# A change to a kernel

A Trainium2 kernel in raw Bass. Each change is traced through the code before it is run; then its result is given, and at the end why.

## The inputs

From the reference program:

~~~python
kernel_name = 'mk_cond_seq_d4_seqx_r4_7ec04a'
~~~

The reference program's inputs, by name, type and shape:

~~~text
x: float32 [4, 512, 256]
condB_gatescore: float32 [4]
itok_B_0_15: int32 [4]
itok_B_0_7: int32 [4]
itok_B_34_63: int32 [4]
fside_Bx16xSxS_0: float32 [4, 16, 512, 512]
mask_Bx1xSxS_bk0: bool [4, 1, 512, 512]
L0_cond_Wq: float32 [256, 256]
L0_cond_bq: float32 [256]
L0_cond_Wk: float32 [256, 256]
L0_cond_bk: float32 [256]
L0_cond_Wv: float32 [256, 256]
L0_cond_bv: float32 [256]
L0_cond_Wo: float32 [256, 256]
L0_cond_bo: float32 [256]
L0_cond_W1: float32 [256, 1024]
L0_cond_b1: float32 [1024]
L0_cond_W2: float32 [1024, 256]
L0_cond_b2: float32 [256]
L0_cond_gamma1: float32 [256]
L0_cond_beta1: float32 [256]
L0_cond_gamma2: float32 [256]
L0_cond_beta2: float32 [256]
L1_cond_down_W: float32 [64, 256]
L1_cond_down_b: float32 [64]
L1_cond_up_W: float32 [256, 64]
L1_cond_up_b: float32 [256]
L1_cond_expert_W: float32 [16, 64, 64]
L1_cond_expert_b: float32 [16, 64]
L1_cond_domain_emb: float32 [16, 64]
L1_cond_ln_gamma: float32 [256]
L1_cond_ln_beta: float32 [256]
L2_cond_Wi: float32 [8, 256, 1024]
L2_cond_bi: float32 [8, 1024]
L2_cond_Wo: float32 [8, 1024, 256]
L2_cond_bo: float32 [8, 256]
L2_cond_gamma: float32 [8, 256]
L2_cond_beta: float32 [8, 256]
L3_cond_W_ada: float32 [256, 512]
L3_cond_b_ada: float32 [512]
L3_cond_Wq: float32 [256, 256]
L3_cond_bq: float32 [256]
L3_cond_Wk: float32 [256, 256]
L3_cond_bk: float32 [256]
L3_cond_Wv: float32 [256, 256]
L3_cond_bv: float32 [256]
L3_cond_Wo: float32 [256, 256]
L3_cond_bo: float32 [256]
L3_cond_W1: float32 [256, 1024]
L3_cond_b1: float32 [1024]
L3_cond_W2: float32 [1024, 256]
L3_cond_b2: float32 [256]
L3_cond_g2: float32 [256]
L3_cond_beta2: float32 [256]
~~~

## The kernel

This version passes the check below. Parts that the changes do not touch are left out, as marked.

~~~python
from contextlib import ExitStack
import concourse.bass as bass
from concourse import mybir
P = 128
B, S, D, F = 4, 512, 256, 1024
H, DH = 16, 16
NT = S // P
ND = D // P
NF = F // P
A = 64
E16, E8 = 16, 8
GH = 4
NG = H // GH
HH = H // 2
UNITS = H * NT
QUADS = UNITS // GH
PT_RING = 8
ROW_RING = 16
BIAS_RING = 6
NEG = -1e30
PARTS_Q = 5
PARTS_K = 3
STACK = [(0, 2, 0, 0), (2, 3, 1, 0), (5, 3, 2, 0)]
ALU = mybir.AluOpType
ACT = mybir.ActivationFunctionType
AX_X = mybir.AxisListType.X
F32 = mybir.dt.float32
BF16 = mybir.dt.bfloat16
I32 = mybir.dt.int32
U8 = mybir.dt.uint8
TWO_PI = 6.283185307179586
PI_HI = 6.28125
PI_MID = round((TWO_PI - PI_HI) * 2 ** 23) / 2 ** 23
PI_LO = TWO_PI - PI_HI - PI_MID
PI_LIMIT = 3.1415925
ROUND = 12582912.0
RSQRT_MAGIC = 1597463007.0
ATTENTIONS = [(0, 0), (1, 0), (2, 0), (0, 1), (3, 0), (1, 1), (2, 1), (3, 1)]
ATT = {sl: a for a, sl in enumerate(ATTENTIONS)}
ALL_UNITS = UNITS * len(ATTENTIONS)
BIASED = {a: n for n, a in enumerate(a for a, (_, l) in enumerate(ATTENTIONS) if l == 1)}
TURN_LAG = 2
ACT_LAG = 3
VEC_LAG = 3
SUM_AT = 9
VALUES_AT = 7 + 2
SPREAD_AT = 13
SPREAD_COPY_AT = 14
NORM_AT = 15
EVENTS = []
SLOTS = 4
RSQRT_STEPS = 4 + 3 * 3
def at(tick, engine, step, *args):
    EVENTS.append((tick, engine, step, args))
def plan_norm(t, s, k):
    for i in range(2):
        at(t + i, "v", "stats", s, k, i)
    for i in range(RSQRT_STEPS):
        at(t + 2 + i // SLOTS, f"v{i % SLOTS}", "rsqrt", s, k, i)
    for i in range(2):
        if k in (3, 4, 5):
            at(t + 3 + i, "v", "apply", s, k, i)
            at(t + 5 + i, "v", "apply_late", s, k, i)
        else:
            at(t + 5, "v", "apply", s, k, i)
    if k == 1:
        at(t + 6, "p", "res_l0", s)
    if k == 6:
        at(t + 6, "p", "res_l3", s)
def plan_turn(t, s, k):
    at(t, "pe", "turn_tokens", s, k)
    at(t + 1, "v", "feature_half", s, k)
    at(t + 1, "a", "feature_half", s, k)
def plan_qkv(t, s, l):
    for c in range(2):
        for i in (2 * c, 2 * c + 1):
            u = t + 6 * c
            at(u, "pe", "qk", s, l, i)
            at(u + 1, "a", "hi", s, l, i)
            at(u + 2, "v", "rest", s, l, i)
            at(u + 3, "a", "mid", s, l, i)
            at(u + 4, "v", "lo", s, l, i)
    at(t + 1, "pe", "v", s, l, 0)
    at(t + 2, "v", "v", s, l, 0)
    at(t + 3, "pe", "v", s, l, 1)
    at(t + 4, "v", "v", s, l, 1)
def plan_ffn(t, s, f):
    for j, (dt, da) in enumerate(zip((0, 0, 1, 3, 3, 6, 6, 6), (1, 1, 4, 4, 4, 7, 7, 7))):
        at(t + dt, "pe", "hidden", s, f, j)
        at(t + da, "a", "gelu", s, f, j)
    for i in range(NT):
        at(t + 9 + i, "pe", "ff_out", s, f, i)
    at(t + 11, "v", "ff_add", s, f, 0)
    at(t + 13, "v", "ff_add", s, f, 1)
def plan_out(t, s, l):
    for i in range(2):
        at(t + i, "pe", "project", s, l, i)
        at(t + i + 1, "v", "residual", s, l, i)
def qkv0(t, s):
    plan_turn(t, s, 0)
    plan_qkv(t + 3, s, 0)
def block0(t, s):
    plan_turn(t, s, 1)
    plan_ffn(t + 3, s, 0)
    t += 17
    at(t, "pe", "turn_expert", s)
    plan_turn(t, s, 2)
    at(t + 1, "v", "expert", s)
    at(t + 3, "pe", "down", s)
    at(t + 3, "a", "down", s)
    at(t + 5, "pe", "expert", s)
    at(t + 5, "a", "expert", s)
    at(t + 6, "pe", "up", s)
    at(t + 6, "v", "up_add", s, 0)
    at(t + 7, "v", "up_add", s, 1)
def block2(t, s):
    plan_turn(t, s, 3)
    at(t + 1, "p", "res_l2", s)
    plan_ffn(t + 3, s, 1)
def qkv3(t, s):
    plan_turn(t, s, 4)
    plan_qkv(t + 3, s, 1)
def block3(t, s):
    plan_turn(t, s, 5)
    plan_ffn(t + 3, s, 2)
    at(t + 17, "a", "store", s)
def norm(k):
    return lambda t, s: plan_norm(t, s, k)
STACKS_AT = [(-6, 5)] + [(-28, 4)] * 2 + [(-7, 4)] + [(-28, 4)] * 3 + [(-7, 4)]
BESIDE = [
    [(0, norm(0), 1), (6, qkv0, 1), (24, norm(0), 2)],
    [(11, qkv0, 2), (12, norm(1), 0), (23, block0, 0), (48, norm(3), 0), (55, block2, 0), (72, norm(4), 0)],
    [(21, block0, 1), (15, norm(1), 1), (22, norm(5), 0), (46, qkv3, 0), (47, norm(3), 1), (58, block2, 1),
     (54, norm(0), 3), (76, norm(4), 1)],
    [(15, qkv0, 3), (19, norm(1), 2), (27, block0, 2), (28, norm(5), 1), (52, norm(3), 2)],
    [(11, qkv3, 1), (12, norm(6), 0), (23, block2, 2), (40, block3, 0), (41, norm(4), 2), (48, norm(5), 2)],
    [(11, qkv3, 2), (12, norm(1), 3), (23, block0, 3), (48, norm(3), 3)],
    [(11, block2, 3), (12, norm(6), 1), (28, block3, 1), (29, norm(4), 3), (36, norm(5), 3), (45, qkv3, 3)],
    [(11, norm(6), 2), (17, block3, 2)],
    [(11, norm(6), 3), (17, block3, 3)],
]
OUTPUT_AT = [None, 8, 8, 12, 8, 8, 8, 8, 8]
for _a, (_s, _l) in enumerate(ATTENTIONS):
    for _c, _t in enumerate(STACKS_AT[_a]):
        at(UNITS * _a + _t, "a", "stack", _s, _l, _c)
plan_norm(-20, 0, 0)
at(-14, "v", "setup_scale")
qkv0(-14, 0)
at(10, "v", "setup_angles")
at(10, "a", "setup_sin")
at(20, "v", "setup_silu")
at(21, "pe", "setup")
at(22, "v", "setup_weights")
for _a, _stages in enumerate(BESIDE):
    if _a:
        plan_out(UNITS * _a + OUTPUT_AT[_a], *ATTENTIONS[_a - 1])
    for _t, _plan, _s in _stages:
        _plan(UNITS * _a + _t, _s)
LAST = max(e[0] for e in EVENTS)
FIRST = min(e[0] for e in EVENTS)
def dense_steps(engine):
    steps = {}
    for t, e, step, args in EVENTS:
        if e == engine:
            steps.setdefault(t, []).append((step, args))
    return steps
def order(engine, step, key):
    found = sorted(((t, n, key(args)) for n, (t, e, st, args) in enumerate(EVENTS) if e == engine and st == step),
                   key=lambda x: x[:2])
    out = {}
    for _, _, k in found:
        out.setdefault(k, len(out))
    return out
TURN = order("pe", "turn_tokens", lambda a: a)
NTH = {(s, k): sum(1 for x in TURN if x[1] == k and TURN[x] < n) for (s, k), n in TURN.items()}
FFN = order("pe", "hidden", lambda a: a[:2])
QKV = order("pe", "qk", lambda a: a[:2])
OUTP = order("pe", "project", lambda a: a[:2])
QKV_BEFORE = {sf: sum(1 for t, e, st, a in EVENTS if e == "pe" and st == "qk" and a[2] == 0 and t < t0)
              for t0, sf in sorted((t, a[:2]) for t, e, st, a in EVENTS if e == "pe" and st == "hidden" and a[2] == 0)}
D2 = order("pe", "down", lambda a: a[0])
assert QKV == ATT and OUTP == ATT and all(D2[s] == s for s in range(B))
_gelus = {t for t, e, st, a in EVENTS if st == "gelu"}
ON_ACT = [U % 2 == 1 and not {U + ACT_LAG - 1, U + ACT_LAG - 2} & _gelus for U in range(ALL_UNITS)]
COPIES_A = [sum(ON_ACT[:U]) for U in range(ALL_UNITS + 1)]
LOADS_A = 12
LOADS_B = 9 + 2 * 7 + 6 + 3 + 4 + 1
EXPERT_LOADS = 3
ROW_LOADS = 5
BIAS_PAIRS = UNITS // 2 * len(BIASED)
def build(nc, T, out):
    with ExitStack() as ctx:
        def sb(name, shape, dt=F32):
            return ctx.enter_context(nc.sbuf_tensor(name, shape, dt))
        def sem(name):
            return ctx.enter_context(nc.semaphore(name))
        ident = sb("ident", [P, P])
        causal = sb("causal", [P, P], BF16)
        identb = sb("identb", [P, P], BF16)
        wq = [sb(f"wq{l}", [P, ND, D]) for l in range(2)]
        wk = [sb(f"wk{l}", [P, ND, D]) for l in range(2)]
        wv = [sb(f"wv{l}", [P, ND, D]) for l in range(2)]
        wo = [sb(f"wo{l}", [P, NG, D]) for l in range(2)]
        bqk = [sb(f"bqk{l}", [P, 4]) for l in range(2)]
        bv = [sb(f"bv{l}", [P, D]) for l in range(2)]
        bo = [sb(f"bo{l}", [P, D]) for l in range(2)]
        b2 = [sb(f"b2_{l}", [P, D]) for l in range(2)]
        b1 = [sb(f"b1_{l}", [P, NF]) for l in range(3)]
        norm_w = [sb(f"norm_w{l}", [P, 4]) for l in range(3)]
        w1 = sb("w1", [P, ND, F])
        w2 = sb("w2", [P, NF, D])
        down_t = sb("down_t", [P, ND, A])
        up_t = sb("up_t", [A + 1, D])
        down_b = sb("down_b", [A, 1])
        ln1 = sb("ln1", [P, 2, D])
        exp_w = sb("exp_w", [A, A])
        exp_wt = sb("exp_wt", [A, A])
        exp_b = sb("exp_b", [A, 3])
        l2row = sb("l2row", [P, 3, D])
        ada = sb("ada", [P, 2 * D])
        gate = sb("gate", [P, B])
        idx = sb("idx", [1, 2 * B], I32)
        xy = [sb(f"xy{i}", [P, NT, D]) for i in range(B)]
        x1 = sb("x1", [P, NT, D])
        h = sb("h", [P, NT, D])
        hT = sb("hT", [P, ND, S])
        qs = sb("qs", [P, H, S], BF16)
        ks = sb("ks", [P, H, S], BF16)
        va = [sb(f"va{i}", [P, NT, H, 32]) for i in range(2)]
        pT = sb("pT", [P, PT_RING, NT, P])
        gT = sb("gT", [P, NF, S])
        bias = sb("bias", [P, BIAS_RING, 2, S])
        prob = sb("prob", [P, 3, S])
        mrow = sb("mrow", [P, ROW_RING])
        rsum = sb("rsum", [P, ROW_RING])
        rinv = sb("rinv", [P, 2 * GH])
        rwide = sb("rwide", [P, 2, P])
        negmask = sb("negmask", [P, NT, S], BF16)
        maskraw = sb("maskraw", [P, 2, S], U8)
        spread = sb("spread", [P, 2 * P])
        ctxn = sb("ctxn", [P, NG, S])
        parts = [gT[:, 0:3, :].rearrange("p n t -> p (n t)").bitcast(BF16)[:, 3 * S * i:3 * S * (i + 1)]
                 .rearrange("p (n t) -> p n t", t=S) for i in range(2)]
        rest = [gT[:, 6 + i, :] for i in range(2)]
        aT = gT[0:A, 0, :]
        eT = sb("eT", [A + 1, S])
        stats = sb("stats", [P, NT, 6])
        mv = sb("mv", [P, NT, 2])
        rstd = sb("rstd", [P, NT])
        nwt = sb("nwt", [P, 3, NT])
        scratch = bias[:].rearrange("p r h k -> p (r h) k")
        w_ada = scratch[:, 0:2, :]
        b_ada = scratch[0:B, 2, :]
        ada4 = scratch[0:B, 3, :]
        down_raw = scratch[0:A, 4, 0:D]
        up_raw = scratch[:, 4, D:D + ND * A].rearrange("p (c a) -> p c a", a=A)
        sin_t = scratch[:, 5, 0:96].rearrange("p (n b) -> p n b", b=B)
        tok_i = scratch[:, 5, 96:96 + B].bitcast(I32)
        freq = scratch[:, 5, 104:105]
        q_dram = nc.dram_tensor("q_parts", (H, PARTS_Q, DH, S), BF16).ap()
        k_dram = nc.dram_tensor("k_parts", (H, PARTS_K, DH, S), BF16).ap()
        ada_dram = nc.dram_tensor("ada_rows", (B, 2 * D), F32).ap()
        bank = [ctx.enter_context(nc.psum_tensor(f"bank{i}", [P, S], F32)) for i in range(8)]
        score_bank, turn_bank, ctx_bank, dense_bank = bank[0:2], bank[2:4], bank[4], bank[5:8]
        load_a = sem("load_a")
        load_b = sem("load_b")
        consts = sem("consts")
        setup_v = sem("setup_v")
        setup_p = sem("setup_p")
        setup_a = sem("setup_a")
        setup_t = sem("setup_t")
        ada_out = sem("ada_out")
        x_in = [sem(f"x_in{s}") for s in range(B)]
        expert_in = sem("expert_in")
        rows_in = sem("rows_in")
        mask_in = [sem(f"mask_in{i}") for i in range(2)]
        mask_neg = sem("mask_neg")
        w1_in = sem("w1_in")
        w2_in = sem("w2_in")
        bias_in = [sem(f"bias_in{i}") for i in range(BIAS_RING)]
        masked = sem("masked")
        tok = [sem(f"tok{k}") for k in range(6)]
        t_psum = sem("t_psum")
        hT_a = sem("hT_a")
        hT_v = sem("hT_v")
        qk_psum = sem("qk_psum")
        v_psum = sem("v_psum")
        hi_done = sem("hi_done")
        rest_done = sem("rest_done")
        mid_done = sem("mid_done")
        lo_done = sem("lo_done")
        parts_out = [sem(f"parts_out{i}") for i in range(4)]
        stack_in = [sem(f"stack_in{i}") for i in range(2)]
        v_done = sem("v_done")
        s_psum = sem("s_psum")
        max_done = sem("max_done")
        p_done = sem("p_done")
        pt_psum = sem("pt_psum")
        pt_a = sem("pt_a")
        pt_v = sem("pt_v")
        inv_done = sem("inv_done")
        ctx_psum = sem("ctx_psum")
        spread_psum = sem("spread_psum")
        spread_done = sem("spread_done")
        ctx_norm = sem("ctx_norm")
        wo_psum = sem("wo_psum")
        wo_done = sem("wo_done")
        f1_psum = sem("f1_psum")
        g_done = sem("g_done")
        f2_psum = sem("f2_psum")
        ff_done = sem("ff_done")
        res_pool = sem("res_pool")
        ad_psum = sem("ad_psum")
        ad_act = sem("ad_act")
        ad_wt = sem("ad_wt")
        up_done = sem("up_done")
        vec = sem("vec")
        stored = sem("stored")
        ctx.enter_context(nc.allow_non_contiguous_dma(reason="vectors of a few hundred elements, features on the partitions"))
        block = ctx.enter_context(nc.Block())
        def unit(U):
            a, u = divmod(U, UNITS)
            l = ATTENTIONS[a][1]
            g, t, j = u // (NT * GH), u // GH % NT, u % GH
            return a, l, g, t, j, GH * g + j, (t + 1) * P if l == 0 else S
        def bias_pair(U):
            return (BIASED[U // UNITS] * UNITS + U % UNITS) // 2
        def prob_of(U):
            _, l, _, _, j, _, n = unit(U)
            return prob[:, U % 3, 0:n] if l == 0 else bias[:, bias_pair(U) % BIAS_RING, U % 2, :]
        def res_count(s, layer):
            name, n = {0: ("res_l0", 2), 2: ("res_l2", 1), 3: ("res_l3", 1)}[layer]
            total = 0
            for _, _, step, args in sorted((t, i, st, a) for i, (t, e, st, a) in enumerate(EVENTS)
                                           if e == "p" and st.startswith("res")):
                total += 2 if step == "res_l0" else 1
                if step == name and args[0] == s:
                    return total
        def load_bias(eng, n):
            a = [x for x in BIASED if BIASED[x] == n // (UNITS // 2)][0]
            _, _, _, t, _, hd, _ = unit(UNITS * a + n % (UNITS // 2) * 2)
            src = T["fside_Bx16xSxS_0"][ATTENTIONS[a][0], hd:hd + 2, t * P:(t + 1) * P, :]
            eng.dma_start(bias[:, n % BIAS_RING, :, :], src.rearrange("h p k -> p h k")).then_inc(bias_in[n % BIAS_RING], 16)
        @block.sync
        def _(sp):
# ... lines 346 to 359 left out
            def weights(n, w1_src, w2_src):
                if n:
                    sp.wait_ge(f1_psum, NF * n)
                sp.dma_start(w1[:], w1_src.rearrange("(c p) n -> p c n", p=P)).then_inc(w1_in, 16)
                if n:
                    sp.wait_ge(f2_psum, 2 * n)
                sp.dma_start(w2[:], w2_src.rearrange("(c p) n -> p c n", p=P)).then_inc(w2_in, 16)
            def parts_to_dram(s, l):
                a = ATT[s, l]
                for i in range(4):
                    c, is_k = i // 2, i % 2
                    hs = slice(c * HH, (c + 1) * HH)
                    if a:
                        sp.wait_ge(stack_in[c], 96 * a)
                    sp.wait_ge(lo_done, 4 * a + i + 1)
                    dram, n = (k_dram, PARTS_K) if is_k else (q_dram, PARTS_Q)
                    for j in range(n):
                        sp.dma_start(dram[hs, j].rearrange("h d t -> h (d t)"),
                                     parts[i % 2][:, j % 3, :]).then_inc(parts_out[i], 16)
            def expert(s):
                if s:
                    sp.wait_ge(ad_act, 2 * s)
                e16 = sp.value_load(idx[0:1, s:s + 1], min_val=0, max_val=E16 - 1)
                sp.dma_start(exp_w[:], T["L1_cond_expert_W"][bass.ds(e16, 1)].rearrange("a o i -> (a o) i")).then_inc(expert_in, 16)
                sp.dma_start(exp_b[:, 0:1], T["L1_cond_expert_b"][bass.ds(e16, 1)].rearrange("a o -> o a")).then_inc(expert_in, 16)
                sp.dma_start(exp_b[:, 1:2], T["L1_cond_domain_emb"][bass.ds(e16, 1)].rearrange("a o -> o a")).then_inc(expert_in, 16)
            def rows(s):
                if s:
                    sp.wait_ge(hT_a, TURN[s - 1, 4] + 1)
                    sp.wait_ge(hT_v, TURN[s - 1, 4] + 1)
                else:
                    sp.wait_ge(ada_out, 16)
                e8 = sp.value_load(idx[0:1, B + s:B + s + 1], min_val=0, max_val=E8 - 1)
                sp.dma_start(b1[1][:], T["L2_cond_bi"][bass.ds(e8, 1)].rearrange("a (j p) -> p (a j)", p=P)).then_inc(rows_in, 16)
                for j, name in enumerate(["L2_cond_bo", "L2_cond_gamma", "L2_cond_beta"]):
                    sp.dma_start(l2row[:, j, :], T[name][bass.ds(e8, 1)].rearrange("a d -> (a d)").partition_broadcast(P)).then_inc(rows_in, 16)
                sp.dma_start(ada[:], ada_dram[s].partition_broadcast(P)).then_inc(rows_in, 16)
            def layer_0(s):
                weights(FFN[s, 0], T["L0_cond_W1"], T["L0_cond_W2"])
            def layer_2(s):
                e8 = sp.value_load(idx[0:1, B + s:B + s + 1], min_val=0, max_val=E8 - 1)
                weights(FFN[s, 1], T["L2_cond_Wi"][bass.ds(e8, 1)].rearrange("a d f -> (a d) f"),
                        T["L2_cond_Wo"][bass.ds(e8, 1)].rearrange("a d f -> (a d) f"))
            def layer_3(s):
                weights(FFN[s, 2], T["L3_cond_W1"], T["L3_cond_W2"])
# ... lines 405 to 437 left out
        def _(pool):
            n_const = [0]
            def const(ins):
                n_const[0] += 1
                ins.then_inc(consts, 1)
                pool.wait_ge(consts, n_const[0])
# ... lines 444 to 449 left out
            def late(dst, src):
                pool.dma_start(dst, src).then_inc(load_b, 16)
# ... lines 452 to 469 left out
            late(gate[:], T["condB_gatescore"].partition_broadcast(P))
            for l, name in enumerate(["L0", "L3"]):
                wo_rows = T[f"{name}_cond_Wo"].rearrange("(g j r) n -> j r g n", g=NG, j=GH)
                for j in range(GH):
# ... lines 474 to 500 left out
            def res(ins):
                pooled[0] += 1
                ins.then_inc(res_pool, 1)
                pool.wait_ge(res_pool, pooled[0])
            def res_l0(s):
                pool.wait_ge(tok[1], NT * NTH[s, 1] + NT)
                res(pool.tensor_tensor(x1[:], x1[:], xy[s][:], ALU.subtract))
                res(pool.tensor_tensor(x1[:], x1[:], b2[0][:].unsqueeze(1).broadcast_to([P, NT, D]), ALU.add))
            def res_l2(s):
                pool.wait_ge(rows_in, 16 * ROW_LOADS * (s + 1))
                pool.wait_ge(t_psum, TURN[s, 3] + 1)
                res(pool.tensor_tensor(xy[s][:], xy[s][:], l2row[:, 0:1, :].broadcast_to([P, NT, D]), ALU.add))
            def res_l3(s):
                pool.wait_ge(tok[5], NT * NTH[s, 5] + NT)
                res(pool.tensor_tensor(xy[s][:], xy[s][:], b2[1][:].unsqueeze(1).broadcast_to([P, NT, D]), ALU.add))
            def mask_load(m):
                pool.dma_start(maskraw[:, m % 2, :],
                               T["mask_Bx1xSxS_bk0"][m // NT, 0, m % NT * P:(m % NT + 1) * P, :]).then_inc(mask_in[m % 2], 16)
            def mask_term(m):
                pool.wait_ge(mask_in[m % 2], 16 * (m // 2 + 1))
                pool.tensor_scalar(negmask[:, m % NT, :], maskraw[:, m % 2, :], NEG, None, ALU.mult).then_inc(mask_neg, 1)
                pool.wait_ge(mask_neg, m + 1)
                if m + 2 < NT * B:
                    mask_load(m + 2)
            def mask_pair(n, t):
                pool.wait_ge(bias_in[n % BIAS_RING], 16 * (n // BIAS_RING + 1))
                b_n = bias[:, n % BIAS_RING, :, :]
                pool.tensor_tensor(b_n, b_n, negmask[:, t:t + 1, :].broadcast_to([P, 2, S]), ALU.add).then_inc(masked, 1)
                pool.wait_ge(masked, n + 1)
# ... lines 530 to 532 left out
            for U in range(FIRST, LAST + 1):
                V = U + MASK_AHEAD
# ... lines 535 to 542 left out
        def _(act):
            def exponentials(U):
                a, l, g, t, j, hd, n = unit(U)
                act.wait_ge(max_done, U + 1)
                if l == 0:
                    if U >= 3:
                        act.wait_ge(pt_psum, U - 2)
                    act.activation(prob_of(U), score_bank[U % 2][:, 0:n], ACT.Exp, bias=mrow[:, U % ROW_RING:U % ROW_RING + 1],
                                   accum_out=rsum[:, U % ROW_RING:U % ROW_RING + 1]).then_inc(p_done, 1)
                else:
                    act.activation(prob_of(U), prob_of(U), ACT.Exp, scale=-1.0, bias=mrow[:, U % ROW_RING:U % ROW_RING + 1],
                                   accum_out=rsum[:, U % ROW_RING:U % ROW_RING + 1]).then_inc(p_done, 1)
            def copy(U):
                a, l, g, t, j, hd, n = unit(U)
                act.wait_ge(pt_psum, U + 1)
                if U >= PT_RING:
                    act.wait_ge(ctx_psum, (U - PT_RING) // GH + 1)
                act.activation(pT[:, U % PT_RING, 0:n // P, :],
                               turn_bank[U % 2][:, 0:n].rearrange("p (k q) -> p k q", q=P),
                               ACT.Identity).then_inc(pt_a, 1)
            def spread_copy(p):
                act.wait_ge(spread_psum, p + 1)
                if p:
                    act.wait_ge(ctx_norm, p)
                act.activation(spread[:], ctx_bank[:, 2 * P:4 * P], ACT.Identity).then_inc(spread_done, 1)
            def stack(s, l, c):
                a, hs = ATT[s, l], slice(c * HH, (c + 1) * HH)
                act.wait_ge(parts_out[2 * c], 16 * PARTS_Q * (a + 1))
                act.wait_ge(parts_out[2 * c + 1], 16 * PARTS_K * (a + 1))
                if a:
                    act.wait_ge(s_psum, UNITS * (a - 1) + UNITS // 2 * (c + 1))
                for r, k, q0, k0 in STACK:
                    rows = slice(r * DH, (r + k) * DH)
                    act.dma_start(qs[rows, hs, :],
                                  q_dram[hs, q0:q0 + k].rearrange("h p d t -> (p d) h t")).then_inc(stack_in[c], 16)
                    act.dma_start(ks[rows, hs, :],
                                  k_dram[hs, k0:k0 + k].rearrange("h p d t -> (p d) h t")).then_inc(stack_in[c], 16)
            def feature_half(s, k):
                act.wait_ge(t_psum, TURN[s, k] + 1)
                w = {0: 0, 1: 1, 5: 2}.get(k)
                if w is None:
                    act.activation(hT[:, 0, :], dense_bank[0][:], ACT.Identity).then_inc(hT_a, 1)
                else:
                    act.activation(hT[:, 0, :], dense_bank[0][:], ACT.Identity, scale=norm_w[w][:, 0:1],
                                   bias=norm_w[w][:, 2:3]).then_inc(hT_a, 1)
            def hi(s, l, i):
                a = ATT[s, l]
                act.wait_ge(qk_psum, 4 * a + i + 1)
                n = PARTS_K if i % 2 else PARTS_Q
                if i >= 2:
                    act.wait_ge(parts_out[i - 2], 16 * n * (a + 1))
                elif a:
                    act.wait_ge(parts_out[i + 2], 16 * n * a)
                act.activation(parts[i % 2][:, 0, :], dense_bank[QK_BANK[i]][:], ACT.Identity,
                               bias=bqk[l][:, i:i + 1]).then_inc(hi_done, 1)
            def mid(s, l, i):
                act.wait_ge(rest_done, 4 * ATT[s, l] + i + 1)
                act.activation(parts[i % 2][:, 1, :], rest[i % 2], ACT.Identity).then_inc(mid_done, 1)
            def gelu(s, f, j):
                n = FFN[s, f]
                if j == 0:
                    for i in (2, 3):
                        act.wait_ge(parts_out[i], 16 * (PARTS_K if i % 2 else PARTS_Q) * QKV_BEFORE[s, f])
                if f == 1 and j == 0:
                    act.wait_ge(rows_in, 16 * ROW_LOADS * (s + 1))
                act.wait_ge(f1_psum, NF * n + j + 1)
                act.activation(gT[:, j, :], dense_bank[FF_BANK[j]][:], ACT.Gelu_apprx_sigmoid if f == 2 else ACT.Gelu,
                               bias=b1[f][:, j:j + 1]).then_inc(g_done, 1)
            def down(s):
                act.wait_ge(ad_psum, 5 * D2[s] + 2)
                act.activation(aT, dense_bank[0][0:A, :], ACT.Gelu, bias=down_b[:]).then_inc(ad_act, 1)
            def expert(s):
                act.wait_ge(ad_psum, 5 * D2[s] + 3)
                act.wait_ge(ad_wt, 2 * D2[s] + 2)
                act.activation(eT[0:A, :], dense_bank[1][0:A, :], ACT.Identity, bias=exp_b[:, 2:3]).then_inc(ad_act, 1)
            def store(s):
                act.wait_ge(ff_done, 2 * FFN[s, 2] + 2)
                act.dma_start(out[s].rearrange("(t p) d -> p t d", p=P), xy[s][:]).then_inc(stored, 16)
            def setup_sin():
                act.wait_ge(setup_v, SETUP_ANGLES)
                act.activation(sin_t[:, 14:16, :], sin_t[:, 12:14, :], ACT.Sin).then_inc(setup_a, 1)
                act.wait_ge(setup_a, 1)
                act.activation(sin_t[:, 16:18, :], sin_t[:, 14:16, :], ACT.Exp, scale=-1.0).then_inc(setup_a, 1)
# ... lines 626 to 630 left out
            for U in range(FIRST, max(LAST + 1, ALL_UNITS + NORM_AT)):
                V = U - ACT_LAG
# ... lines 633 to 639 left out
                V = U - SPREAD_COPY_AT
# ... lines 641 to 649 left out
        def _(v):
            n_setup = [0]
            def step(ins):
                n_setup[0] += 1
                ins.then_inc(setup_v, 1)
                v.wait_ge(setup_v, n_setup[0])
            count = [0]
            def link(ins):
                count[0] += 1
                ins.then_inc(vec, 1)
                v.wait_ge(vec, count[0])
            r = lambda i: sin_t[:, i, :]
            def setup_scale():
                v.wait_ge(load_a, 16 * LOADS_A)
                step(v.tensor_scalar(wq[0][:], wq[0][:], 0.25, None, ALU.mult))
                step(v.tensor_scalar(bqk[0][:, 0:4:2], bqk[0][:, 0:4:2], 0.25, None, ALU.mult))
                assert n_setup[0] == SETUP_SCALE
# ... lines 667 to 685 left out
            def setup_silu():
                v.wait_ge(setup_a, 2)
                step(v.tensor_scalar(sin_t[:, 18:20, :], sin_t[:, 16:18, :], 1.0, None, ALU.add))
                step(v.reciprocal(sin_t[:, 20:22, :], sin_t[:, 18:20, :]))
                step(v.tensor_tensor(sin_t[:, 22:24, :], sin_t[:, 20:22, :], sin_t[:, 14:16, :], ALU.mult))
                assert n_setup[0] == SETUP_SILU
            def setup_weights():
                v.wait_ge(setup_t, 3)
                step(v.tensor_tensor(ada4, dense_bank[0][0:B, :], b_ada, ALU.add))
                step(v.tensor_scalar(ada4[:, 0:D], ada4[:, 0:D], 1.0, None, ALU.add))
                assert n_setup[0] == SETUP_ADA
                step(v.tensor_copy(down_t[:], dense_bank[1][:, 0:ND * A].rearrange("p (c a) -> p c a", a=A)))
                step(v.tensor_copy(up_t[0:A, :], dense_bank[2][0:A, 0:D]))
                assert n_setup[0] == SETUP_V
            def state(s, k):
                return x1 if k == 1 else xy[s]
            def stats_of(s, k, i):
                if k == 0:
                    v.wait_ge(x_in[s], 16)
                for t in (2 * i, 2 * i + 1):
                    count[0] += 1
                    v.bn_stats(stats[:, t, :], state(s, k)[:, t, :]).then_inc(vec, 1)
# ... lines 708 to 733 left out
            def norm_rows(k):
                return {3: (ln1[:, 0, :], ln1[:, 1, :]), 4: (l2row[:, 1, :], l2row[:, 2, :]),
                        5: (ada[:, 0:D], ada[:, D:2 * D])}[k]
# ... lines 737 to 763 left out
            def feature_half(s, k):
                v.wait_ge(t_psum, TURN[s, k] + 1)
                w = {0: 0, 1: 1, 5: 2}.get(k)
                if w is None:
                    v.tensor_copy(hT[:, 1, :], dense_bank[1][:]).then_inc(hT_v, 1)
                else:
                    v.tensor_scalar(hT[:, 1, :], dense_bank[1][:], norm_w[w][:, 1:2], norm_w[w][:, 3:4],
                                    ALU.mult, ALU.add).then_inc(hT_v, 1)
            def rest_of(s, l, i):
                v.wait_ge(hi_done, 4 * ATT[s, l] + i + 1)
                v.scalar_tensor_tensor(out=rest[i % 2], in0=dense_bank[QK_BANK[i]][:], scalar=bqk[l][:, i:i + 1],
                                       in1=parts[i % 2][:, 0, :], op0=ALU.add, op1=ALU.subtract).then_inc(rest_done, 1)
            def lo(s, l, i):
                v.wait_ge(mid_done, 4 * ATT[s, l] + i + 1)
                v.tensor_tensor(parts[i % 2][:, 2, :], rest[i % 2], parts[i % 2][:, 1, :],
                                ALU.subtract).then_inc(lo_done, 1)
            def values_out(s, l, i):
                a = ATT[s, l]
                if a < 2:
                    v.wait_ge(consts, CONSTS)
                v.wait_ge(v_psum, 2 * a + i + 1)
                for t in (2 * i, 2 * i + 1):
                    v.tensor_tensor(va[a % 2][:, t, :, 0:DH],
                                    dense_bank[V_BANK[i]][:, (t % 2) * D:(t % 2 + 1) * D].rearrange("p (h d) -> p h d", d=DH),
                                    bv[l][:].rearrange("p (h d) -> p h d", d=DH), ALU.add).then_inc(v_done, 1)
            def pairs(psum):
                return psum[:].rearrange("p (t d) -> p t d", d=D)
            def residual(s, l, i):
                v.wait_ge(wo_psum, 2 * ATT[s, l] + i + 1)
                tt = slice(2 * i, 2 * i + 2)
                dst = xy[s] if l else x1
                link(v.tensor_tensor(dst[:, tt, :], pairs(dense_bank[i]), xy[s][:, tt, :], ALU.add))
                v.tensor_tensor(dst[:, tt, :], dst[:, tt, :], bo[l][:].unsqueeze(1).broadcast_to([P, 2, D]),
                                ALU.add).then_inc(wo_done, 1)
                v.wait_ge(wo_done, 2 * ATT[s, l] + i + 1)
# ... lines 799 to 812 left out
            def expert(s):
                v.wait_ge(ad_psum, 5 * D2[s] + 1)
                v.tensor_copy(exp_wt[:], dense_bank[2][0:A, 0:A]).then_inc(ad_wt, 1)
                v.wait_ge(expert_in, 16 * EXPERT_LOADS * (s + 1))
                v.tensor_tensor(exp_b[:, 2:3], exp_b[:, 0:1], exp_b[:, 1:2], ALU.add).then_inc(ad_wt, 1)
            def up_add(s, i):
                v.wait_ge(ad_psum, 5 * D2[s] + 4 + i)
                tt = slice(2 * i, 2 * i + 2)
                v.tensor_tensor(xy[s][:, tt, :], pairs(dense_bank[UP_BANK[i]]), xy[s][:, tt, :], ALU.add).then_inc(up_done, 1)
                v.wait_ge(up_done, 2 * D2[s] + i + 1)
            def maxima(U):
                a, l, g, t, j, hd, n = unit(U)
                m = mrow[:, U % ROW_RING:U % ROW_RING + 1]
                if l == 0:
                    v.wait_ge(s_psum, U + 1)
                    v.tensor_reduce(m, score_bank[U % 2][:, 0:n], AX_X, ALU.max, negate=True).then_inc(max_done, 1)
                else:
                    if j % 2 == 0:
                        v.wait_ge(masked, bias_pair(U) + 1)
                    v.wait_ge(s_psum, U + 1)
                    v.tensor_tensor_reduce(out=prob_of(U), in0=score_bank[U % 2][:], in1=prob_of(U), scale=-1.0,
                                           scalar=3e38, op0=ALU.add, op1=ALU.min, accum_out=m).then_inc(max_done, 1)
            def copy(U):
                a, l, g, t, j, hd, n = unit(U)
                v.wait_ge(pt_psum, U + 1)
                if U >= PT_RING:
                    v.wait_ge(ctx_psum, (U - PT_RING) // GH + 1)
                v.tensor_copy(pT[:, U % PT_RING, 0:n // P, :],
                              turn_bank[U % 2][:, 0:n].rearrange("p (k q) -> p k q", q=P)).then_inc(pt_v, 1)
            def invert(p):
                u = 2 * GH * p % ROW_RING
                v.wait_ge(p_done, 2 * GH * (p + 1))
                link(v.reciprocal(rinv[:], rsum[:, u:u + 2 * GH]))
                if p:
                    v.wait_ge(spread_psum, p)
                v.tensor_copy(rwide[:].rearrange("p w (j r) -> p (w j) r", r=32),
                              rinv[:].unsqueeze(2).broadcast_to([P, 2 * GH, 32])).then_inc(inv_done, 1)
            def normalize(p):
                a, w = p // (QUADS // 2), p % (QUADS // 2) * 2
                g, t = divmod(w, NT)
                if w == 0 and a:
                    v.wait_ge(wo_psum, 2 * a)
                v.wait_ge(spread_done, p + 1)
                v.tensor_tensor(ctxn[:, g, t * P:(t + 2) * P], ctx_bank[:, 0:2 * P], spread[:], ALU.mult).then_inc(ctx_norm, 1)
# ... lines 857 to 862 left out
            def slot(i, U):
                for name, args in small[i].get(U, []):
                    do[name](*args)
            for U in range(FIRST, max(LAST + 1, ALL_UNITS + NORM_AT + 1)):
                slot(0, U)
                V = U - VEC_LAG
# ... lines 869 to 874 left out
                V = U - SUM_AT
                if 0 <= V < ALL_UNITS and V % (2 * GH) == 0:
                    invert(V // (2 * GH))
                V = U - NORM_AT
# ... lines 879 to 886 left out
        def _(pe):
# ... lines 888 to 901 left out
            def turn_tokens(s, k):
                dense_banks_free(issued)
                src = h if k in (0, 1, 5) else xy[s]
                for t in range(NT):
                    pe.wait_ge(tok[k], NT * NTH[s, k] + t + 1)
                    for c in range(ND):
                        mm = pe.transpose(dense_bank[c][:, t * P:(t + 1) * P], src[:, t, c * P:(c + 1) * P], ident[:])
                mm.then_inc(t_psum, 1)
                issued["turn"] += 1
            def hT_ready(s, k):
                pe.wait_ge(hT_a, TURN[s, k] + 1)
                pe.wait_ge(hT_v, TURN[s, k] + 1)
# ... lines 914 to 931 left out
            def v_rows(s, l, i):
                if i:
                    pe.wait_ge(rest_done, 4 * ATT[s, l] + 2)
                for t in (2 * i, 2 * i + 1):
                    for c in range(ND):
                        mm = pe.matmul(dense_bank[V_BANK[i]][:, (t % 2) * D:(t % 2 + 1) * D], hT[:, c, t * P:(t + 1) * P],
                                       wv[l][:, c, :], start=c == 0, stop=c == ND - 1)
                mm.then_inc(v_psum, 1)
            def project(s, l, i):
                if i == 0:
                    dense_banks_free(issued)
                    pe.wait_ge(ctx_norm, QUADS // 2 * (ATT[s, l] + 1))
                for t in (2 * i, 2 * i + 1):
                    for g in range(NG):
                        mm = pe.matmul(dense_bank[i][:, (t % 2) * D:(t % 2 + 1) * D], ctxn[:, g, t * P:(t + 1) * P],
                                       wo[l][:, g, :], start=g == 0, stop=g == NG - 1)
                mm.then_inc(wo_psum, 1)
                if i == 1:
                    issued["out"] += 1
            def hidden(s, f, j):
                n = FFN[s, f]
                if j == 0:
                    hT_ready(s, (1, 3, 5)[f])
                    pe.wait_ge(w1_in, 16 * (n + 1))
                if j >= 3:
                    pe.wait_ge(g_done, NF * n + j - 2)
                for c in range(ND):
                    mm = pe.matmul(dense_bank[FF_BANK[j]][:], w1[:, c, j * P:(j + 1) * P], hT[:, c, :],
                                   start=c == 0, stop=c == ND - 1)
                mm.then_inc(f1_psum, 1)
# ... lines 962 to 974 left out
            def turn_expert(s):
                pe.wait_ge(expert_in, 16 * EXPERT_LOADS * (s + 1))
                pe.wait_ge(ff_done, 2 * FFN[s, 0] + 2)
                pe.transpose(dense_bank[2][0:A, 0:A], exp_w[:], ident[0:A, 0:A]).then_inc(ad_psum, 1)
            def down(s):
                hT_ready(s, 2)
                if not D2[s]:
                    pe.wait_ge(setup_v, SETUP_V)
                for c in range(ND):
                    mm = pe.matmul(dense_bank[0][0:A, :], down_t[:, c, :], hT[:, c, :], start=c == 0, stop=c == ND - 1)
                mm.then_inc(ad_psum, 1)
            def expert(s):
                pe.wait_ge(ad_act, 2 * D2[s] + 1)
                pe.wait_ge(ad_wt, 2 * D2[s] + 1)
                pe.matmul(dense_bank[1][0:A, :], exp_wt[:], aT, start=True, stop=True).then_inc(ad_psum, 1)
            def up(s):
                pe.wait_ge(ad_act, 2 * D2[s] + 2)
                for t in range(NT):
                    mm = pe.matmul(dense_bank[UP_BANK[t // 2]][:, (t % 2) * D:(t % 2 + 1) * D], eT[:, t * P:(t + 1) * P],
                                   up_t[:], start=True, stop=True)
                    if t % 2:
                        mm.then_inc(ad_psum, 1)
                issued["up"] += 1
# ... lines 998 to 1010 left out
            def scores(U):
                a, l, g, t, j, hd, n = unit(U)
                if U % (UNITS // 2) == 0:
                    pe.wait_ge(stack_in[hd // HH], 96 * (a + 1))
                if U >= 2:
                    pe.wait_ge(p_done if unit(U - 2)[1] == 0 else max_done, U - 1)
                mm = pe.matmul(score_bank[U % 2][:, 0:n], qs[:, hd, t * P:(t + 1) * P], ks[:, hd, 0:n],
                               start=True, stop=l == 1)
                if l == 0:
                    mm = pe.matmul(score_bank[U % 2][:, n - P:n], identb[:], causal[:], start=False, stop=True)
                mm.then_inc(s_psum, 1)
            def copied(U):
                pe.wait_ge(pt_v, U - COPIES_A[U])
                if COPIES_A[U]:
                    pe.wait_ge(pt_a, COPIES_A[U])
            def turn(U):
                a, l, g, t, j, hd, n = unit(U)
                pe.wait_ge(p_done, U + 1)
                if U >= 2:
                    copied(U - 1)
                for k in range(n // P):
                    mm = pe.transpose(turn_bank[U % 2][:, k * P:(k + 1) * P], prob_of(U)[:, k * P:(k + 1) * P], ident[:])
                mm.then_inc(pt_psum, 1)
            def values(w):
                a, l, g, t, _, _, n = unit(GH * w)
                copied(GH * (w + 1))
                if w % QUADS == 0:
                    pe.wait_ge(v_done, 4 * (a + 1))
                if w % 2 == 0 and w:
                    pe.wait_ge(ctx_norm, w // 2)
                for k in range(n // P):
                    for j in range(GH):
                        mm = pe.matmul(ctx_bank[32 * j:32 * (j + 1), w % 2 * P:(w % 2 + 1) * P], va[a % 2][:, k, GH * g + j, :],
                                       pT[:, (GH * w + j) % PT_RING, k, :], start=k == 0, stop=k == n // P - 1)
                mm.then_inc(ctx_psum, 1)
            def spread_sums(p):
                pe.wait_ge(inv_done, p + 1)
                if p:
                    pe.wait_ge(spread_done, p)
                for w in range(2):
                    mm = pe.transpose(ctx_bank[:, (2 + w) * P:(3 + w) * P], rwide[:, w, :], ident[:])
                mm.then_inc(spread_psum, 1)
# ... lines 1053 to 1056 left out
            for U in range(FIRST, max(LAST + 1, ALL_UNITS + NORM_AT + 1)):
# ... lines 1058 to 1061 left out
                V = U - TURN_LAG
                if 0 <= V < ALL_UNITS:
                    turn(V)
                V = U - VALUES_AT
                if 0 <= V < ALL_UNITS and V % GH == 0:
                    values(V // GH)
                V = U - SPREAD_AT
# ... lines 1069 to 1072 left out
QK_BANK = (2, 0, 1, 2)
V_BANK = (1, 0)
FF_BANK = (2, 0, 1, 2, 0, 1, 2, 0)
FF_OUT_BANK = (1, 2)
UP_BANK = (2, 0)
MASK_AHEAD = 4
CONST_WO = 4
CONSTS = CONST_WO + 7
SETUP_SCALE = 2
SETUP_ANGLES = SETUP_SCALE + 5 + 2 + 2 * 8
SETUP_SILU = SETUP_ANGLES + 3
SETUP_ADA = SETUP_SILU + 2
SETUP_V = SETUP_ADA + 2
_NAMES = ["x", "condB_gatescore", "itok_B_0_15", "itok_B_0_7", "itok_B_34_63", "fside_Bx16xSxS_0", "mask_Bx1xSxS_bk0"]
# ... lines 1087 to 1090 left out
def kernel(**inputs):
# ... lines 1092 to 1100 left out
    T = {n: nc.dram_tensor("in_" + n, a.shape, mybir.dt.from_np(a.dtype), kind="ExternalInput").ap()
         for n, a in arrays.items()}
    out = nc.dram_tensor("out_0", (B, S, D), F32, kind="ExternalOutput").ap()
# ... lines 1104 to 1107 left out
~~~

## The check

Each version is built for the chip and then run in the instruction-level simulator with its race detector on. The run must end, and the outputs must be finite and agree with the reference within bounds. A version can fail by a data race, a semaphore race, a deadlock, NaN or inf, wrong values, a read of memory that it has not written, or a refusal by the build. The simulator fills memory that was never written with NaN and refuses most reads of bytes that still belong to an earlier tile.

## Change 1, to the kernel above

~~~diff
--- before.py
+++ after.py
@@ -44,7 +44,7 @@
 VEC_LAG = 3
 SUM_AT = 9
 VALUES_AT = 7 + 2
-SPREAD_AT = 13
+SPREAD_AT = 12
 SPREAD_COPY_AT = 14
 NORM_AT = 15
 EVENTS = []
@@ -136,8 +136,8 @@
     [(11, qkv3, 1), (12, norm(6), 0), (23, block2, 2), (40, block3, 0), (41, norm(4), 2), (48, norm(5), 2)],
     [(11, qkv3, 2), (12, norm(1), 3), (23, block0, 3), (48, norm(3), 3)],
     [(11, block2, 3), (12, norm(6), 1), (28, block3, 1), (29, norm(4), 3), (36, norm(5), 3), (45, qkv3, 3)],
-    [(11, norm(6), 2), (17, block3, 2)],
-    [(11, norm(6), 3), (17, block3, 3)],
+    [(9, norm(6), 2), (15, block3, 2)],
+    [(9, norm(6), 3), (15, block3, 3)],
 ]
 OUTPUT_AT = [None, 8, 8, 12, 8, 8, 8, 8, 8]
 for _a, (_s, _l) in enumerate(ATTENTIONS):
~~~

### Trace

1. Hunks.
 - Hunk 1: `SPREAD_AT` 13 → 12. It moves `spread_sums` in the PE loop; touches `ctx_bank` columns 256:512, `rwide`, `inv_done`, `spread_done`, `spread_psum`.
 - Hunk 2: in the last two `BESIDE` rows `norm(6)` moves 11 → 9 and `block3` 17 → 15. It touches `xy[s]`, `stats`, `h`, the dense banks, `tok[5]`, and, through the gelu ticks, `ON_ACT`.

2. Ticks of the context work. `VALUES_AT` is 9 and `V % GH == 0`, so `values(w)` is issued at tick 4w+9: w=2p at 8p+9, w=2p+1 at 8p+13. The guard of `spread_sums` is left out; `invert` uses `V % (2 * GH) == 0`, and one call per p on that grid gives 8p+13 before and 8p+12 now. In the old tick 8p+13 the values block is printed ahead of the spread block. Old PE order: values(2p), values(2p+1), spread(p). New order: values(2p), spread(p), values(2p+1). For p=0 these are ticks 9, 12, 13; for p=63 they are 513, 516, 517.

3. Does the early transpose break an accumulation? `values` runs k=0..n//P-1 with `start=k == 0`, and finishes its groups inside one call. A transpose between two calls clears status bits only, not data, and values(2p+1) starts fresh. No partial sum is lost.

4. Can `spread_sums(p)` block? It waits `inv_done` p+1 (`invert` at Vector tick 8p+9) and `spread_done` p (`spread_copy(p-1)` at ACT tick 8p+6). `invert` needs `p_done` 8p+8, produced by units up to 8p+7. All lie earlier than tick 8p+12, so no cycle shows.

5. Who orders values(2p+1) before `normalize(p)`? It reads `ctx_bank[:, 0:2 * P]`, both halves, after `v.wait_ge(spread_done, p + 1)`. `spread_copy(p)` waits `spread_psum` p+1. Formerly the spread transpose followed values(2p+1) on PE, whose matmuls complete in program order, so that chain covered both halves. Now it covers values(2p) only.

6. Is there another wait? In the middle, p=10: `normalize(10)` is at Vector tick 95, where the lagged unit is 92. Unit 92 is even, so `ON_ACT` is false and Vector makes the copy, with `ctx_psum` wait (92-8)//4+1 = 22, meaning values(21) has finished. The `V = U - VEC_LAG` block stands above the `NORM_AT` block, so this incidental wait covers the middle, assuming its left-out body calls `copy`.

7. The last trip, p=63: `normalize(63)` is at tick 519, lagged unit 516, beyond `ALL_UNITS` = 512, so there is no such copy. The last copy is unit 511, whose wait is (511-8)//4+1 = 126. values(127) raises `ctx_psum` to 128. Nothing Vector has waited on implies 127 or 128 quads done. `normalize(63)` can read columns 128:256 while values(127) writes them.

8. ACT's `spread_copy(63)` at tick 518 waits `spread_psum` 64 and `ctx_norm` 63. values(127), issued after that `spread_psum` increment, writes the same bank. In the middle, later score units can order ACT through `s_psum` and `max_done`; at the tail the last exponential is unit 511, whose scores precede values(127) on PE. The Trainium skill's PSUM page says that TensorE writing and ScalarE reading one bank and quadrant at once collide even on disjoint columns. All four quadrants are shared here.

9. Could dense work supply an edge near 517? The row-7 `block3` stores at 448+15+17 = 480, and `plan_out` for the last attention begins at 512+8 = 520. No planned event falls in 512..519, so none does.

10. Hunk 2. `project` i=0,1 are at +8,+9; `residual` at +9,+10; `stats` now at +9,+10. `plan_out` events are added before the stage events, so at a shared tick the residual should come first on Vector, and it ends with a `wo_done` wait; `stats` i reads exactly tiles 2i, 2i+1 that residual i wrote. `apply` falls at +14 and the turn at +15, the old spacing. Bodies of `apply` and `dense_banks_free` are left out. `COPIES_A` is recomputed from `ON_ACT`, so `copied` follows the new split. This hunk shows no fault.

11. Weighing: the lost edge is structural at p=63 on every schedule: values(127) against both `spread_copy(63)` and `normalize(63)`, with no semaphore between. Wrong values would depend on timing; the unordered accesses do not. The forecast is a data race on `ctx_bank`, reported before any output comparison.

Verdict before the run: it fails with a data race (chance of passing: 4 in 100).

### Result

The version failed with a data race.

~~~text
PsumBankConflict: PSUM bank conflict (core 0): Activation READ(bank4) and the earlier PE WRITE(bank4) both use PSUM bank 4, partitions 0-31, and nothing orders them: the earlier instruction is PE instruction #5207 and engine Activation is only synchronized with PE instructions through #5198.
Prior Instruction I-16363 :  PE Matmult out=[dt.float32@bank4_set+128:[[512, 32], [1, 128]]] in=[dt.float32@pT_set+2304:[[4096, 128], [1, 128]], dt.float32@va1_set+1408:[[2048, 128], [1, 32]]] start_tensor_calc=False stop_tensor_calc=False tile_size=(128, 32) tile_position=(0, 0) 
Current Instruction I-4072 : ACT Activation wait:S[ctx_norm]>=63 out=[dt.float32@spread_set:[[256, 128], [1, 256]]] in=[dt.float32@bank4_set+256:[[512, 128], [1, 256]], 0, 1, 0] func=ActivationFunctionType.Identity  update:S[spread_done]++1
~~~

## Trying a fix

Step 8 found this, and steps 5 and 7 its twin. Activation's `ctx_norm` >= 63 marks `spread_copy(63)`; PE #5207, output offset 128, head 12, is in `values(127)`, past #5198. The line `SPREAD_AT = 12` exposed it; one wait before `spread_done` covers both readers.

~~~diff
--- before.py
+++ after.py
@@ -563,4 +563,5 @@
             def spread_copy(p):
                 act.wait_ge(spread_psum, p + 1)
+                act.wait_ge(ctx_psum, 2 * p + 2)
                 if p:
                     act.wait_ge(ctx_norm, p)
~~~

`values(2p+1)` raises `ctx_psum` to 2p+2, so the copy follows it, and `normalize(p)` inherits that through `spread_done`. The increment to 2p+3 needs `ctx_norm` p+1, hence follows the wait. `values(2p+1)` at tick 8p+13 precedes the copy at 8p+14 and needs only earlier copies, so no cycle shows. The remaining risk is hunk 2, where `residual` and `stats` share ticks and their order is likely the event order. Chance of passing: 89 in 100.

The patched version passed the check.

The run confirms that one wait in `spread_copy` orders both readers of the bank, and that both hunks pass together in the simulator; the patched version was not run on a chip. It cures the fault. The copy can no longer start before `values(2p+1)` has ended, an overlap that the shared bank forbids anyway. Neither hunk was tested alone, so hunk 2 is not proven by itself.

## Why change 1 failed

The deciding rule is in the message and in the Trainium skill's PSUM page: two engines on one bank and quadrant collide even at disjoint columns. A chip whose accesses overlap would raise the error and mostly misread.

In the original kernel both blocks ran in tick 8p+13 with values printed first. PE matmuls complete in program order, so `spread_psum` vouched for both quads.

The trace in hindsight. One phrase in step 7 is false: it says that nothing Vector has waited on implies 127 quads done. `normalize(63)` waits `spread_done` 64, which follows values(126) as step 5 says, so 127 quads are implied; only the 128th, values(127), is not, and the verdict stands. Steps 5, 7 and 8 decided it: the swapped PE order, the tail beyond unit 511, and the Activation read in the same bank. Recounting gives the same values: ticks 513, 516, 517; last `ctx_psum` wait (511-8)//4+1 = 126; events at 480 and 520.

The second pair, `normalize(63)` against values(127), was not reported; the patched version orders it too, because `spread_done` again follows both quads. That version also passes with the moved `norm(6)` and `block3` and with change 1's own gelu ticks and `ON_ACT` split, which supports step 10 in the simulator.

Steps 2, 6, 8 and 10 leaned on left-out lines: the spread guard, the `VEC_LAG` body, the tick of scores, and the Vector dispatch with `apply`.

To carry over. When a schedule offset moves a PE step whose semaphore also vouches for earlier matmuls in the same PSUM bank, recompute which matmuls that semaphore still covers on every trip, and look above all at the last one, where incidental waits from later units no longer exist.
